# A change to a kernel

A Trainium2 kernel in Tile for eight cores. Each change is traced through the code before it is run; then its result is given, and at the end why.

## The inputs

From the reference program:

~~~python
kernel_name = 'mk_adaln_d1_jaxref_r2_a8e631'
~~~

The reference program's inputs, by name, type and shape, before any split over the cores:

~~~text
L0_attn_x: bfloat16 [2, 4096, 512]
L0_attn_time_maa_x: bfloat16 [512]
L0_attn_time_maa_wkvrg: bfloat16 [5, 512]
L0_attn_tm_w1: bfloat16 [512, 160]
L0_attn_tm_w2: bfloat16 [5, 32, 512]
L0_attn_time_decay: bfloat16 [512]
L0_attn_td_w1: bfloat16 [512, 64]
L0_attn_td_w2: bfloat16 [64, 512]
L0_attn_time_faaaa: bfloat16 [16, 32]
L0_attn_Wr: bfloat16 [512, 512]
L0_attn_Wk: bfloat16 [512, 512]
L0_attn_Wv: bfloat16 [512, 512]
L0_attn_Wg: bfloat16 [512, 512]
L0_attn_Wo: bfloat16 [512, 512]
L0_attn_ln_w: bfloat16 [512]
L0_attn_ln_b: bfloat16 [512]
L0_ffn_w_gate: bfloat16 [1408, 512]
L0_ffn_w_up: bfloat16 [1408, 512]
L0_ffn_w_down: bfloat16 [512, 1408]
L0_c: bfloat16 [2, 512]
L0_wmod: bfloat16 [512, 3072]
~~~

## The kernel

This version passes the check below.

~~~python
import contextlib
import numpy as np
import ml_dtypes
import concourse.bass as bass
from concourse import mybir
A = mybir.AluOpType
F = mybir.ActivationFunctionType
X = mybir.AxisListType.X
BF = mybir.dt.bfloat16
F16 = mybir.dt.float16
F32 = mybir.dt.float32
U16 = mybir.dt.uint16
I32 = mybir.dt.int32
LV = (16, 8, 4, 2)
def input_shard_spec():
    all8 = ("core_a", "core_b", "hbm")
    return {
        "L0_c": ("core_a", None),
        "L0_ffn_w_gate": (all8, None),
        "L0_ffn_w_up": (all8, None),
        "L0_ffn_w_down": (all8, None),
    }
def _decay_sums():
    m = np.zeros((128, 6, 128), np.float32)
    for c in range(4):
        for p in range(32):
            col = c * 32 + p
            for li, l in enumerate(LV):
                mid = (p // (2 * l)) * 2 * l + l
                lo, hi = (p + 1, mid) if p < mid else (mid, p)
                m[c * 32 + lo:c * 32 + hi, li, col] = 1
            m[c * 32:c * 32 + p, 4, col] = 1
            m[c * 32 + p + 1:c * 32 + 32, 5, col] = 1
    d = np.zeros((128, 4), np.float32)
    for c in range(4):
        d[c * 32:c * 32 + 32, c] = 1
    return np.concatenate([m.reshape(128, 768), d], axis=1).astype(ml_dtypes.bfloat16)
def _masks():
    s = np.arange(32)[:, None]
    t = np.arange(32)[None, :]
    ms = []
    for l in LV:
        ms.append(((s // (2 * l)) == (t // (2 * l))) & (s % (2 * l) < l) & (t % (2 * l) >= l))
    return np.tile(np.stack(ms, 1).astype(np.uint16), (4, 1, 1)).copy()
def _near_mask():
    s = np.arange(32)[:, None]
    t = np.arange(32)[None, :]
    m = (s == t) | ((t % 2 == 1) & (s == t - 1))
    return np.tile(m.astype(np.float32), (4, 1)).astype(ml_dtypes.bfloat16)
def _head_ones():
    m = np.zeros((128, 4), np.float32)
    for i in range(4):
        m[32 * i:32 * i + 32, i] = 1
    return m.astype(ml_dtypes.bfloat16)
def _core_table():
    t = np.zeros((8, 16), np.float32)
    for r in range(8):
        for j in range(3):
            t[r, j] = 1.0 if j < r % 4 else 0.0
        t[r, 8] = 0.0 if r % 4 == 0 else 1.0
        t[r, 9 + r // 4] = 1.0
    return t
def kernel(tc, ins, outs):
    nc = tc.nc
    V, S, G, T = nc.vector, nc.scalar, nc.gpsimd, nc.tensor
    g = lambda n: ins["L0_" + n]
    xf = g("attn_x")[:, :, :].rearrange("b t c -> (b t) c")
    outf = outs[0][:, :, :].rearrange("b t c -> (b t) c")
    t_sum = nc.inline_tensor(_decay_sums())
    t_mask = nc.inline_tensor(_masks())
    t_raw = nc.inline_tensor(_near_mask())
    t_ones = nc.inline_tensor(_head_ones())
    t_core = nc.inline_tensor(_core_table())
    t_id = nc.inline_tensor(np.eye(128).astype(ml_dtypes.bfloat16))
    pid = nc.sync.partition_id()
    def bc(ap, shape, axis):
        return ap.unsqueeze(axis).broadcast_to(shape)
    with tc.sbuf_pool(name="keep", bufs=1) as kp, contextlib.ExitStack() as stk:
        ident = kp.tile([128, 128], BF, name="ident")
        identh = kp.tile([128, 128], F16, name="identh")
        rows = kp.tile([40, 128], BF, name="rows")
        def rowload(i, ap, n):
            nc.scalar.dma_start(out=rows[i:i + n, :], in_=ap)
        rowload(0, g("c")[:, :].rearrange("o (k p) -> (o k) p", p=128), 4)
        nc.scalar.dma_start(out=ident[:], in_=t_id[:, :])
        rowload(4, g("attn_time_maa_x")[:].rearrange("(k p) -> k p", p=128), 4)
        rowload(8, g("attn_time_maa_wkvrg")[:, :].rearrange("f (k p) -> (f k) p", p=128), 20)
        rowload(28, g("attn_time_faaaa")[:, :].rearrange("(a b) c -> a (b c)", a=4), 4)
        rowload(32, g("attn_ln_w")[:].rearrange("(k p) -> k p", p=128), 4)
        rowload(36, g("attn_ln_b")[:].rearrange("(k p) -> k p", p=128), 4)
        xts = [kp.tile([128, 2, 512], BF, name=f"xt{q}") for q in range(4)]
        halo = kp.tile([1, 512], BF, name="halo")
        core = kp.tile([128, 16], F32, name="core")
        def xload(q):
            nc.sync.dma_start(out=xts[q][:],
                              in_=xf[bass.ds(pid * 1024 + q * 256, 256), :].rearrange("(g p) c -> p g c", p=128))
        V.tensor_copy(identh[:], ident[:])
        cb1 = kp.tile([128, 512], BF, name="cb1")
        sbb = kp.tile([128, 512], BF, name="sbb")
        gbb = kp.tile([128, 512], BF, name="gbb")
        wo = kp.tile([128, 4, 512], BF, name="wo")
        vec = kp.tile([128, 40], F32, name="vec")
        mhalf = kp.tile([128, 16], F32, name="mhalf")
        G.memset(mhalf[:], -0.5)
        rhat = kp.tile([128, 4, 1024], BF, name="rhat")
        vt = kp.tile([128, 8, 512], BF, name="vt")
        act = kp.tile([128, 8, 512], BF, name="act")
        g2 = kp.tile([128, 4, 1024], BF, name="g2")
        zst = [kp.tile([128, 4, 32, 9], F32, name=f"zst{q}") for q in range(4)]
        V.memset(zst[0][:, :, :, 0], 0.0)
        dch = kp.tile([128, 4, 32], F32, name="dch")
        cum = kp.tile([128, 4, 33], F32, name="cum")
        V.memset(cum[:, :, 0:1], 1.0)
        zer = kp.tile([128, 8], F32, name="zer")
        V.memset(zer[:], 0.0)
        fin = kp.tile([128, 132], F32, name="fin")
        fall = kp.tile([128, 8, 132], F32, name="fall")
        wsend = kp.tile([128, 2112], BF, name="wsend")
        lw = [kp.tile([128, 2, 512], BF, name=f"lw{q}") for q in range(4)]
        kT = [kp.tile([128, 4, 256], BF, name=f"kT{q}") for q in range(4)]
        rT = [kp.tile([128, 4, 256], BF, name=f"rT{q}") for q in range(4)]
        sums = kp.tile([128, 772], BF, name="sums")
        masks = kp.tile([128, 4, 32], U16, name="masks")
        nearm = kp.tile([128, 32], BF, name="nearm")
        ones = kp.tile([128, 4], BF, name="ones")
        onu = kp.tile([128, 4, 4], BF, name="onu")
        def quant(pool, src, P, nb, dst, eng_mul, tg=""):
            am = pool.tile([P, nb], F32, name="q_am" + tg)
            V.tensor_reduce(am[:], src, X, A.max, apply_absolute_value=True)
            sc = pool.tile([P, nb], F32, name="q_sc" + tg)
            V.tensor_scalar(sc[:], am[:], 16384.0 / 6.0, 16384.0 * 1e-12, A.mult, A.max)
            rs = pool.tile([P, nb], F32, name="q_rs" + tg)
            V.reciprocal(rs[:], sc[:])
            y = pool.tile([P, nb, 16], F16, name="q_y" + tg)
            eng_mul.tensor_tensor(y[:], src, bc(rs[:], [P, nb, 16], 2), A.mult)
            yf = y[:].rearrange("p a b -> p (a b)").bitcast(U16)
            V.tensor_scalar(yf, yf, 255.0, None, A.add)
            V.tensor_scalar(yf, yf, 0xFE00, None, A.bitwise_and)
            eng_mul.tensor_tensor(dst, y[:], bc(sc[:], [P, nb, 16], 2), A.mult)
        with tc.sbuf_pool(name="w1", bufs=1, reuse_waits="tile") as w1, \
                tc.psum_pool(name="pb", bufs=1, reuse_waits="tile") as pb, \
                tc.sbuf_pool(name="t2", bufs=2, reuse_waits="tile") as t2:
            def bank(shape=(128, 512), dt=F32, tg="x"):
                return pb.tile(list(shape), dt, name="b" + tg, tag="b" + tg, bufs={"x": 1, "m": 2, "p": 2, "z": 1, "e": 2}[tg])
            def wload(name, eng=nc.sync):
                t = w1.tile([128, 4, 512], BF, name="w_" + name)
                eng.dma_start(out=t[:], in_=g("attn_" + name)[:, :].rearrange("(k p) n -> p k n", p=128))
                return t
            def modload(j):
                t = w1.tile([128, 4, 512], BF, name="wm", bufs=2)
                nc.scalar.dma_start(out=t[:], in_=g("wmod")[:, j * 512:j * 512 + 512].rearrange("(k p) n -> p k n", p=128))
                return t
            xload(0)
            wmods = []
            for j in range(2):
                t = w1.tile([128, 4, 512], BF, name="wm", bufs=2)
                nc.sync.dma_start(out=t[:], in_=g("wmod")[:, j * 512:j * 512 + 512].rearrange("(k p) n -> p k n", p=128))
                wmods.append(t)
            nc.sync.dma_start(out=halo[:], in_=xf[bass.ds((pid * 1024 + 8191) % 8192, 1), :])
            nc.sync.dma_start(out=core[:], in_=t_core[bass.ds(pid, 1), :].broadcast_to([128, 16]))
            tw1 = w1.tile([128, 4, 160], BF, name="tw1")
            nc.sync.dma_start(out=tw1[:], in_=g("attn_tm_w1")[:, :].rearrange("(k p) n -> p k n", p=128))
            tw2 = w1.tile([128, 512], BF, name="tw2")
            nc.sync.dma_start(out=tw2[:], in_=g("attn_tm_w2")[0:4, :, :].rearrange("f a c -> (f a) c"))
            tw2b = w1.tile([32, 512], BF, name="tw2b")
            nc.sync.dma_start(out=tw2b[:], in_=g("attn_tm_w2")[4, :, :])
            td1 = w1.tile([128, 4, 64], BF, name="td1")
            nc.sync.dma_start(out=td1[:], in_=g("attn_td_w1")[:, :].rearrange("(k p) n -> p k n", p=128))
            td2 = w1.tile([65, 512], BF, name="td2")
            nc.sync.dma_start(out=td2[0:64, :], in_=g("attn_td_w2")[:, :])
            nc.sync.dma_start(out=td2[64:65, :], in_=g("attn_time_decay")[:].unsqueeze(0))
            wk = wload("Wk")
            wr = wload("Wr")
            xload(1)
            nc.sync.dma_start(out=sums[:], in_=t_sum[:, :])
            wv = wload("Wv")
            nc.sync.dma_start(out=masks[:], in_=t_mask[:, :, :])
            nc.sync.dma_start(out=nearm[:], in_=t_raw[:, :])
            wgt = wload("Wg")
            xload(2)
            xload(3)
            nc.sync.dma_start(out=wo[:], in_=g("attn_Wo")[:, :].rearrange("(k p) n -> p k n", p=128))
            nc.sync.dma_start(out=ones[:], in_=t_ones[:, :])
            pv = bank((128, 40), BF)
            T.transpose(pv[:], rows[:], ident[0:40, 0:40])
            V.tensor_copy(vec[:], pv[:])
            cT, maax, maa, uu = vec[:, 0:4], vec[:, 4:8], vec[:, 8:28], vec[:, 28:32]
            lnw, lnb = vec[:, 32:36], vec[:, 36:40]
            th = w1.tile([128, 4], F32, name="th")
            S.activation(th[:], cT, F.Tanh, scale=0.5)
            sc2 = w1.tile([128, 4], F32, name="sc2")
            V.scalar_tensor_tensor(sc2[:], th[:], 1.0, cT, A.add, A.mult)
            scb = w1.tile([128, 4, 128], BF, name="scb")
            V.tensor_scalar(scb[:], bc(sc2[:], [128, 4, 128], 2), 0.5, None, A.mult)
            pm = bank((128, 8))
            for j in range(8):
                for k in range(4):
                    T.matmul(pm[:, j:j + 1], lhsT=wmods[j // 4][:, k, (j % 4) * 128:(j % 4) * 128 + 128],
                             rhs=scb[:, k, 0:1], start=(k == 0), stop=(k == 3), skip_group_check=True)
            sa = w1.tile([128, 4], F32, name="sa")
            ca = w1.tile([128, 4], F32, name="ca")
            V.tensor_copy(sa[:], pm[:, 0:4])
            V.tensor_scalar(ca[:], pm[:, 4:8], 1.0, None, A.add)
            V.tensor_tensor(onu[:], bc(ones[:], [128, 4, 4], 1), bc(uu, [128, 4, 4], 2), A.mult)
            tw1x = w1.tile([128, 4, 160], BF, name="tw1x")
            G.tensor_tensor(tw1x[:], tw1[:], bc(maax, [128, 4, 160], 2), A.mult)
            def value_weights():
                wvs = w1.tile([128, 4, 16], F32, name="wvs")
                V.tensor_reduce(wvs[:], wv[:].rearrange("p k (h v) -> p k h v", v=32), X, A.add)
                V.tensor_scalar(wvs[:], wvs[:], 1.0 / 32, None, A.mult)
                G.tensor_tensor(wv[:].rearrange("p k (h v) -> p (k h) v", v=32),
                                wv[:].rearrange("p k (h v) -> p (k h) v", v=32),
                                bc(wvs[:].rearrange("p k h -> p (k h)"), [128, 64, 32], 2), A.subtract)
            def modulation_rows():
                gab = t2.tile([128, 512], BF, name="gab", tag="tg")
                for j, dst in ((3, sbb), (4, cb1), (2, gab), (5, gbb)):
                    wm2 = modload(j)
                    p = bank()
                    for k in range(4):
                        T.matmul(p[:], lhsT=scb[:, k, :], rhs=wm2[:, k, :], start=(k == 0), stop=(k == 3))
                    if j == 3:
                        S.copy(dst[:], p[:])
                    elif j == 4:
                        S.add(dst[:], p[:], 1.0)
                    else:
                        vv = t2.tile([128, 512], F32, name="ww")
                        S.copy(vv[:], p[:])
                        ab = t2.tile([128, 512], BF, name="ab", tag="tg")
                        S.activation(ab[:], p[:], F.Abs)
                        V.tensor_scalar(vv[:], vv[:], 0.0, 0.5, A.is_ge, A.subtract)
                        V.scalar_tensor_tensor(dst[:], ab[:], 0.25, vv[:], A.max, A.mult)
                G.tensor_tensor(wo[:], wo[:], bc(gab[:], [128, 4, 512], 1), A.mult)
                G.tensor_scalar(gbb[:], gbb[:], 2.0, None, A.mult)
            wq = [w1.tile([88, 2, 512], BF, name=f"wq{m}") for m in range(2)]
            wdq = w1.tile([64, 1408], BF, name="wdq")
            def ffn_quant():
                for m, nm in ((0, "gate"), (1, "up")):
                    wg_r = w1.tile([88, 2, 512], BF, name="wg_r", tag="wraw")
                    nc.scalar.dma_start(out=wg_r[:], in_=g("ffn_w_" + nm)[:, :].rearrange("(a p) c -> p a c", p=88))
                    quant(w1, wg_r[:].rearrange("p b (n z) -> p (b n) z", z=16), 88, 64,
                          wq[m][:].rearrange("p b (n z) -> p (b n) z", z=16), G, "w")
                wd_r = w1.tile([64, 1408], BF, name="wd_r", tag="wraw")
                nc.scalar.dma_start(out=wd_r[:], in_=g("ffn_w_down")[:, :])
                quant(w1, wd_r[:].rearrange("p (n z) -> p n z", z=16), 64, 88,
                      wdq[:].rearrange("p (n z) -> p n z", z=16), G, "w")
            def ffn_transposes():
                for m in range(2):
                    for k in range(4):
                        p = bank((128, 176), BF, tg="x")
                        for a in range(2):
                            T.transpose(p[:, a * 88:a * 88 + 88], wq[m][:, a, k * 128:k * 128 + 128], ident[0:88, 0:88])
                        S.copy(wsend[:, m * 704 + k * 176:m * 704 + k * 176 + 176], p[:])
                for k0, k1 in ((0, 6), (6, 11)):
                    p = bank((128, 64 * (k1 - k0)), BF)
                    for k in range(k0, k1):
                        T.transpose(p[:, (k - k0) * 64:(k - k0) * 64 + 64], wdq[:, k * 128:k * 128 + 128], ident[0:64, 0:64])
                    S.copy(wsend[:, 1408 + k0 * 64:1408 + k1 * 64], p[:])
            def ln_stats(src, n, P=128):
                st = t2.tile([P, n, 6], F32, name=f"st{P}")
                mv = t2.tile([P, n, 2], F32, name=f"mv{P}")
                for i in range(n):
                    V.bn_stats(st[:, i, :], src(i))
                for i in range(n):
                    V.bn_aggr(mv[:, i, :], st[:, i, :])
                ve = t2.tile([P, n], F32, name=f"ve{P}")
                G.tensor_scalar(ve[:], mv[:, :, 1], 1e-5, None, A.add)
                rstd = t2.tile([P, n], F32, name=f"rstd{P}")
                G.tensor_tensor(rstd[:], ve[:], mhalf[0:P, 0:n], A.pow)
                return mv, rstd
            def halo_column(dst):
                mv, rstd = ln_stats(lambda i: halo[:], 1, 1)
                hn = t2.tile([1, 512], F16, name="hn", tag="tg")
                V.tensor_scalar(hn[:], halo[:], mv[:, 0, 0:1], rstd[:, 0:1], A.subtract, A.mult)
                ph = bank((128, 4))
                for ct in range(4):
                    T.matmul(ph[:, ct:ct + 1], lhsT=hn[:, ct * 128:ct * 128 + 128], rhs=identh[0:1, 0:1],
                             start=True, stop=True, skip_group_check=True)
                hc = w1.tile([128, 4], F32, name="hc")
                V.tensor_tensor(hc[:], ph[:], ca[:], A.mult)
                V.tensor_tensor(hc[:], hc[:], sa[:], A.add)
                V.tensor_scalar(dst, hc[:], core[:, 8:9], None, A.mult)
            class Q:
                pass
            def front(q, prev):
                o = Q()
                mv, rstd = ln_stats(lambda i: xts[q][:, i, :], 2)
                xn = t2.tile([128, 2, 512], F16, name="xn")
                for i in range(2):
                    V.tensor_scalar(xn[:, i, :], xts[q][:, i, :], mv[:, i, 0:1], rstd[:, i:i + 1], A.subtract, A.mult)
                hT = t2.tile([128, 4, 258], F16, name="hT")
                if prev is None:
                    halo_column(hT[:, :, 1])
                else:
                    G.tensor_copy(hT[:, :, 1], prev.hT[:, :, 257])
                for cp in range(2):
                    pt = bank((128, 2, 256), F16)
                    for c2 in range(2):
                        ct = 2 * cp + c2
                        for i in range(2):
                            T.transpose(pt[:, c2, i * 128:i * 128 + 128], xn[:, i, ct * 128:ct * 128 + 128], identh[:])
                    for c2 in range(2):
                        ct = 2 * cp + c2
                        S.activation(hT[:, ct, 2:258], pt[:, c2, :], F.Identity, scale=ca[:, ct:ct + 1], bias=sa[:, ct:ct + 1])
                o.hT, o.hh = hT, hT[:, :, 2:258]
                sx = t2.tile([128, 4, 256], F16, name="sx")
                o.ins = V.tensor_tensor(sx[:], hT[:, :, 1:257], o.hh, A.subtract)
                o.sx = sx
                o.mA = t2.tile([128, 256], F16, name="mA")
                o.mB = t2.tile([32, 256], F16, name="mB")
                for dst, c0, c1 in ((o.mA, 0, 128), (o.mB, 128, 160)):
                    p = bank((c1 - c0, 256))
                    for k in range(4):
                        T.matmul(p[:], lhsT=tw1[:, k, c0:c1], rhs=o.hh[:, k, :], start=(k == 0), stop=False)
                    for k in range(4):
                        T.matmul(p[:], lhsT=tw1x[:, k, c0:c1], rhs=sx[:, k, :], start=False, stop=(k == 3))
                    S.activation(dst[:], p[:], F.Tanh)
                return o
            def mix(o, f, direct, adder):
                dl = t2.tile([128, 4, 256], F16, name="dl")
                for cp in range(2):
                    p = bank((128, 2, 256), tg="m")
                    for c2 in range(2):
                        ct = 2 * cp + c2
                        if f < 4:
                            T.matmul(p[:, c2, :], lhsT=tw2[32 * f:32 * f + 32, ct * 128:ct * 128 + 128],
                                     rhs=o.mA[32 * f:32 * f + 32, :], start=True, stop=True, skip_group_check=True)
                        else:
                            T.matmul(p[:, c2, :], lhsT=tw2b[:, ct * 128:ct * 128 + 128], rhs=o.mB[:],
                                     start=True, stop=True, skip_group_check=True)
                    for c2 in range(2):
                        ct = 2 * cp + c2
                        bias = maa[:, f * 4 + ct:f * 4 + ct + 1]
                        if direct:
                            V.scalar_tensor_tensor(dl[:, ct, :], p[:, c2, :], bias, o.sx[:, ct, :], A.add, A.mult)
                        else:
                            S.activation(dl[:, ct, :], p[:, c2, :], F.Identity, bias=bias)
                if not direct:
                    V.tensor_tensor(dl[:], dl[:], o.sx[:], A.mult)
                xm = t2.tile([128, 4, 256], F16, name="xm")
                adder.tensor_tensor(xm[:], dl[:], o.hh, A.add)
                return xm
            def proj_w(q, o):
                xw = mix(o, 0, False, V)
                p = bank((64, 256), tg="p")
                for k in range(4):
                    T.matmul(p[:], lhsT=td1[:, k, :], rhs=xw[:, k, :], start=(k == 0), stop=(k == 3))
                tw = t2.tile([65, 256], F16, name="tw")
                G.memset(tw[64:65, :], 1.0)
                S.activation(tw[0:64, :], p[:], F.Tanh)
                for i in range(2):
                    p = bank(tg="p")
                    T.matmul(p[:], lhsT=tw[:, i * 128:i * 128 + 128], rhs=td2[:], start=True, stop=True)
                    ww = t2.tile([128, 512], F32, name="ww")
                    V.tensor_scalar(ww[:], p[:], 30.0, None, A.min)
                    S.activation(lw[q][:, i, :], ww[:], F.Exp)
            def proj(w, xm, t):
                for cp in range(2):
                    p = bank((128, 2, 256), tg="p")
                    for c2 in range(2):
                        ct = 2 * cp + c2
                        for k in range(4):
                            T.matmul(p[:, c2, :], lhsT=w[:, k, ct * 128:ct * 128 + 128], rhs=xm[:, k, :],
                                     start=(k == 0), stop=(k == 3), skip_group_check=True)
                    S.copy(t[:, 2 * cp:2 * cp + 2, :], p[:])
            def proj_k(q, o):
                proj(wk, mix(o, 1, False, V), kT[q])
            def proj_r(q, o):
                proj(wr, mix(o, 3, True, V), rT[q])
                for i in range(2):
                    V.tensor_tensor(rhat[:, :, q * 256 + i * 128:q * 256 + i * 128 + 128], rT[q][:, :, i * 128:i * 128 + 128],
                                    o.ep[i][:, 0], A.mult)
            def proj_v(q, o):
                xv = mix(o, 2, True, V)
                for i in range(2):
                    p = bank(tg="p")
                    for k in range(4):
                        T.matmul(p[:], lhsT=xv[:, k, i * 128:i * 128 + 128], rhs=wv[:, k, :], start=(k == 0), stop=(k == 3))
                    S.copy(vt[:, 2 * q + i, :], p[:])
            def proj_g(q, o):
                xg = mix(o, 4, False, V)
                for cp in range(2):
                    p = bank((128, 2, 256), tg="p")
                    for c2 in range(2):
                        ct = 2 * cp + c2
                        for k in range(4):
                            T.matmul(p[:, c2, :], lhsT=wgt[:, k, ct * 128:ct * 128 + 128], rhs=xg[:, k, :],
                                     start=(k == 0), stop=(k == 3), skip_group_check=True)
                    tg = t2.tile([128, 2, 256], BF, name="tg")
                    S.activation(tg[:], p[:], F.Tanh, scale=0.5)
                    V.scalar_tensor_tensor(g2[:, 2 * cp:2 * cp + 2, q * 256:q * 256 + 256], tg[:], 1.0, p[:], A.add, A.mult)
            def decays(q, o):
                o.ep, o.kt = [], []
                for i in range(2):
                    ep = t2.tile([128, 2, 4, 128], BF, name="ep", bufs=4)
                    for cp in range(2):
                        p = bank((128, 2, 2, 128), tg="e")
                        for c2 in range(2):
                            ct = 2 * cp + c2
                            T.matmul(p[:, c2], lhsT=lw[q][:, i, ct * 128:ct * 128 + 128], rhs=sums[:, 512:768],
                                     start=True, stop=True, skip_group_check=True)
                        S.activation(ep[:, :, 2 * cp:2 * cp + 2, :].rearrange("p a c t -> p c a t"), p[:], F.Exp, scale=-1.0)
                    kh = t2.tile([128, 4, 128], BF, name="kh")
                    V.tensor_tensor(kh[:], kT[q][:, :, i * 128:i * 128 + 128], ep[:, 1], A.mult)
                    p = bank((128, 512), BF, tg="e")
                    for ct in range(4):
                        T.transpose(p[:, ct * 128:ct * 128 + 128], kh[:, ct, :], ident[:])
                    kt = t2.tile([128, 512], BF, name="kt", bufs=4)
                    S.copy(kt[:], p[:])
                    o.ep.append(ep)
                    o.kt.append(kt)
            def states(q, o):
                pd = bank((128, 4, 8), tg="e")
                for i in range(2):
                    for ct in range(4):
                        T.matmul(pd[:, ct, 4 * i:4 * i + 4], lhsT=lw[q][:, i, ct * 128:ct * 128 + 128],
                                 rhs=sums[:, 768:772], start=True, stop=True, skip_group_check=True)
                c0 = 8 * q
                S.activation(dch[:, :, c0:c0 + 8], pd[:], F.Exp, scale=-1.0)
                zt = zst[q]
                for j in range(4):
                    zq = bank((128, 256), tg="z")
                    for i in range(2):
                        for hg in range(4):
                            for h in range(4):
                                f0 = hg * 128 + h * 32
                                T.matmul(zq[32 * h:32 * h + 32, i * 128 + hg * 32:i * 128 + hg * 32 + 32],
                                         lhsT=o.kt[i][32 * j:32 * j + 32, f0:f0 + 32],
                                         rhs=vt[32 * j:32 * j + 32, 2 * q + i, f0:f0 + 32],
                                         start=True, stop=True, skip_group_check=True)
                    S.copy(zt[:].rearrange("p h v c -> p c (h v)")[:, 1 + j:9:4],
                           zq[:].rearrange("p (c x) -> p c x", c=2))
                if q:
                    V.tensor_copy(zt[:, :, :, 0], zst[q - 1][:, :, :, 8])
                dx = t2.tile([128, 4, 32, 9], F32, name="dx", bufs=1)
                G.memset(dx[:, :, :, 0], 0.0)
                G.tensor_copy(dx[:, :, :, 1:9], bc(dch[:, :, c0:c0 + 8], [128, 4, 32, 8], 2))
                fl = lambda t: t[:].rearrange("p h v c -> p (h v c)")
                V.tensor_tensor_scan(fl(zt), fl(dx), fl(zt), 0.0, A.mult, A.add)
                for ct in range(4):
                    V.tensor_tensor_scan(cum[:, ct, c0 + 1:c0 + 9], dch[:, ct, c0:c0 + 8], zer[:],
                                         cum[:, ct, c0:c0 + 1], A.mult, A.add)
            def head(q, o):
                proj_w(q, o)
                proj_k(q, o)
                if q == 0:
                    value_weights()
            f0 = front(0, None)
            head(0, f0)
            f1 = front(1, f0)
            decays(0, f0)
            proj_v(0, f0)
            states(0, f0)
            head(1, f1)
            proj_r(0, f0)
            proj_g(0, f0)
            with tc.issue_after(f1.ins.ins):
                ffn_quant()
            f2 = front(2, f1)
            decays(1, f1)
            proj_v(1, f1)
            states(1, f1)
            head(2, f2)
            proj_r(1, f1)
            proj_g(1, f1)
            f3 = front(3, f2)
            modulation_rows()
            decays(2, f2)
            proj_v(2, f2)
            head(3, f3)
            states(2, f2)
            proj_r(2, f2)
            decays(3, f3)
            proj_v(3, f3)
            states(3, f3)
            V.tensor_copy(fin[:, 0:128].rearrange("p (h v) -> p h v", h=4), zst[3][:, :, :, 8])
            V.tensor_copy(fin[:, 128:132], cum[:, :, 32])
            with tc.collective(replica_groups=[list(range(8))], shared_outs=[fall[:]], sems=1) as cc:
                inc = cc.remote_dma_broadcast_einops(fall[:], fin[:], remote_sem=cc.sems[0], repeat="R p f -> S p R f")
                cc.wait_inc(cc.sems[0], inc, acquire=[fall[:]])
            proj_r(3, f3)
            ffn_transposes()
            proj_g(2, f2)
            proj_g(3, f3)
        s1 = stk.enter_context(tc.sbuf_pool(name="s1", bufs=1, reuse_waits="tile"))
        wall = s1.tile([128, 8, 2112], BF, name="wall")
        x1s = [s1.tile([128, 512], BF, name=f"x1{i}") for i in range(8)]
        hqs = [s1.tile([128, 512], BF, name=f"hq{i}") for i in range(8)]
        with tc.sbuf_pool(name="s2", bufs=2, reuse_waits="tile") as s2, \
                tc.psum_pool(name="pz", bufs=1, reuse_waits="tile") as pz, tc.psum_pool(name="pe", bufs=1, reuse_waits="tile") as pe:
            cs3 = s2.tile([128, 3, 132], F32, name="cs3", bufs=1)
            V.tensor_scalar(cs3[:], fall[:, 0:3, :], core[:, 9:10], None, A.mult)
            V.scalar_tensor_tensor(cs3[:], fall[:, 4:7, :], core[:, 10:11], cs3[:], A.mult, A.add)
            dm = s2.tile([128, 3, 4], F32, name="dm", bufs=1)
            V.tensor_scalar(dm[:], cs3[:, :, 128:132], 1.0, None, A.subtract)
            V.tensor_tensor(dm[:], dm[:], bc(core[:, 0:3], [128, 3, 4], 2), A.mult)
            V.tensor_scalar(dm[:], dm[:], 1.0, None, A.add)
            sin = s2.tile([128, 4, 32], F32, name="sin", bufs=1)
            c3 = lambda j: cs3[:, j, 0:128].rearrange("p (h v) -> p h v", h=4)
            V.tensor_scalar(sin[:], c3(0), core[:, 0:1], None, A.mult)
            for j in range(1, 3):
                V.tensor_tensor(sin[:], sin[:], bc(dm[:, j, :], [128, 4, 32], 2), A.mult)
                V.scalar_tensor_tensor(sin[:], c3(j), core[:, j:j + 1], sin[:], A.mult, A.add)
            sib = s2.tile([128, 4, 128], BF, name="sib", bufs=1)
            V.memset(sib[:], 0.0)
            for i in range(4):
                V.tensor_copy(sib[32 * i:32 * i + 32, :, 32 * i:32 * i + 32], sin[32 * i:32 * i + 32])
            sbd = [s2.tile([128, 4, 4, 128], BF, name=f"sbd{z}", bufs=1) for z in range(2)]
            for t in sbd:
                G.memset(t[:].rearrange("p c h v -> p (c h v)").bitcast(F32), 0.0)
            with tc.collective(replica_groups=[list(range(8))], shared_outs=[wall[:]], sems=1) as cc:
                inc = cc.remote_dma_broadcast_einops(wall[:], wsend[:], remote_sem=cc.sems[0], repeat="R p f -> S p R f")
                cc.wait_inc(cc.sems[0], inc, acquire=[wall[:]])
            near = [[s2.tile([128, 4, 128], BF, name=f"{n}{z}", bufs=1) for n in ("p0e", "p0o", "p1")] for z in range(2)]
            for t in near[0] + near[1]:
                G.memset(t[:].rearrange("p a b -> p (a b)").bitcast(F32), 0.0)
            def bank(shape=(128, 512), dt=F32, tg="e"):
                return pe.tile(list(shape), dt, name="z" + tg, tag="z" + tg, bufs=2 if tg == "e" else 1)
            def rsqrt(x, n):
                r = s2.tile([128, n], F32, name="rsq_r")
                u = s2.tile([128, n], F32, name="rsq_u")
                V.tensor_scalar(r[:].bitcast(I32), x[:].bitcast(I32), 1, None, A.logical_shift_right)
                V.tensor_scalar(r[:].bitcast(I32), r[:].bitcast(I32), -1, 0x5F3759DF, A.mult, A.add)
                for _ in range(2):
                    V.scalar_tensor_tensor(u[:], r[:], -0.5, r[:], A.mult, A.mult)
                    V.tensor_tensor(u[:], u[:], x[:], A.mult)
                    V.scalar_tensor_tensor(r[:], u[:], 1.5, r[:], A.add, A.mult)
                return r
            levs = {}
            def scores(gi):
                q, pr = gi // 2, gi % 2
                tk = pr * 128
                kk, rr = kT[q][:, :, tk:tk + 128], rT[q][:, :, tk:tk + 128]
                e = s2.tile([128, 4, 4, 128], BF, name="e")
                for ct in range(4):
                    p = bank((128, 4, 128), tg="e")
                    T.matmul(p[:], lhsT=lw[q][:, pr, ct * 128:ct * 128 + 128], rhs=sums[:, 0:512], start=True, stop=True)
                    S.activation(e[:, :, ct, :], p[:], F.Exp, scale=-1.0)
                p0e, p0o, p1 = near[gi % 2]
                ev, od = slice(0, 128, 2), slice(1, 128, 2)
                G.tensor_tensor(p0e[:, :, ev], kk[:, :, ev], rr[:, :, ev], A.mult)
                G.tensor_tensor(p0o[:, :, od], kk[:, :, od], rr[:, :, od], A.mult)
                G.tensor_tensor(p1[:, :, ev], kk[:, :, ev], rr[:, :, od], A.mult)
                c = bank((128, 4, 2, 4), tg="e")
                for hg in range(4):
                    T.matmul(c[:, hg, 0, :], lhsT=p0e[:, hg, :], rhs=onu[:, hg, :], start=True, stop=True, skip_group_check=True)
                    T.matmul(c[:, hg, 1, :], lhsT=p0o[:, hg, :], rhs=onu[:, hg, :], start=True, stop=False, skip_group_check=True)
                    T.matmul(c[:, hg, 1, :], lhsT=p1[:, hg, :], rhs=ones[:], start=False, stop=True, skip_group_check=True)
                cs = s2.tile([128, 16, 2], BF, name="cs")
                S.copy(cs[:].rearrange("p (h i) z -> p h i z", i=4), c[:].rearrange("p h z i -> p h i z"))
                av = act[:, gi, :].rearrange("p (h b z) -> p h b z", h=16, z=2)
                G.tensor_tensor(av, nearm[:].rearrange("p (b z) -> p b z", z=2).unsqueeze(1).broadcast_to([128, 16, 16, 2]),
                                cs[:].unsqueeze(2).broadcast_to([128, 16, 16, 2]), A.mult)
                Ls = levs[gi] = []
                for li, l in enumerate(LV):
                    L = s2.tile([128, 4, 128], BF, name=f"L{li}")
                    sp = lambda ap: ap.rearrange("p c (b z) -> p c b z", z=2 * l)
                    V.tensor_tensor(sp(L[:])[:, :, :, 0:l], sp(kk)[:, :, :, 0:l], sp(e[:, li])[:, :, :, 0:l], A.mult)
                    V.tensor_tensor(sp(L[:])[:, :, :, l:2 * l], sp(rr)[:, :, :, l:2 * l], sp(e[:, li])[:, :, :, l:2 * l], A.mult)
                    Ls.append(L)
            def grams(gi):
                Ls = levs.pop(gi)
                z = pz.tile([128, 4, 512], F32, name="q", tag="q")
                for li in range(4):
                    for hg in range(4):
                        for j in range(4):
                            for i in range(4):
                                x = Ls[li][32 * i:32 * i + 32, hg, 32 * j:32 * j + 32]
                                T.matmul(z[32 * j:32 * j + 32, i, 128 * li + 32 * hg:128 * li + 32 * hg + 32],
                                         lhsT=x, rhs=x, start=True, stop=True, skip_group_check=True)
                av = act[:, gi, :].rearrange("p (h i t) -> p i h t", i=4, h=4)
                for li in range(4):
                    V.copy_predicated(av, masks[:, li, :].unsqueeze(1).unsqueeze(1).broadcast_to([128, 4, 4, 32]),
                                      z[:, :, li * 128:li * 128 + 128].rearrange("p i (h t) -> p i h t", h=4))
            def stage_y(gi):
                y = bank(tg="y")
                sb = sbd[gi % 2]
                for i in range(4):
                    S.copy(sb[32 * i:32 * i + 32, :, :, 32 * i:32 * i + 32],
                           zst[gi // 2][32 * i:32 * i + 32, :, :, 4 * (gi % 2):4 * (gi % 2) + 4].rearrange("p h v c -> p c h v"))
                rin = s2.tile([128, 4, 4, 32], BF, name="rin")
                gin = G.tensor_tensor(rin[:], rhat[:, :, gi * 128:gi * 128 + 128].rearrange("p h (c t) -> p h c t", t=32),
                                bc(cum[:, :, 4 * gi:4 * gi + 4], [128, 4, 4, 32], 3), A.mult)
                for i in range(4):
                    for hg in range(4):
                        c0 = hg * 128 + i * 32
                        for j in range(4):
                            T.matmul(y[32 * j:32 * j + 32, c0:c0 + 32],
                                     lhsT=act[32 * j:32 * j + 32, gi, hg * 128 + i * 32:hg * 128 + i * 32 + 32],
                                     rhs=vt[32 * j:32 * j + 32, gi, c0:c0 + 32],
                                     start=(i == 0 and hg == 0), stop=False, skip_group_check=True)
                for hg in range(4):
                    for j in range(4):
                        T.matmul(y[32 * j:32 * j + 32, hg * 128:hg * 128 + 128],
                                 lhsT=rhat[:, hg, gi * 128 + 32 * j:gi * 128 + 32 * j + 32], rhs=sb[:, j, hg, :],
                                 start=False, stop=False, skip_group_check=True)
                for hg in range(4):
                    T.matmul(y[:, hg * 128:hg * 128 + 128],
                             lhsT=rin[:, hg].rearrange("p c t -> p (c t)"), rhs=sib[:, hg, :],
                             start=False, stop=True, skip_group_check=True)
                sq = s2.tile([128, 512], BF, name="sq")
                S.activation(sq[:], y[:], F.Square)
                ss = s2.tile([128, 16], F32, name="ss")
                V.tensor_reduce(ss[:], sq[:].rearrange("p (h v) -> p h v", v=32), X, A.add)
                sv = s2.tile([128, 16], F32, name="sv")
                V.tensor_scalar(sv[:], ss[:], 1.0 / 32, 1e-5, A.mult, A.add)
                rs16 = rsqrt(sv, 16)
                yn = s2.tile([128, 512], BF, name="yn")
                yi[:] = [gin, V.tensor_tensor(yn[:].rearrange("p (h v) -> p h v", v=32), y[:].rearrange("p (h v) -> p h v", v=32),
                                bc(rs16[:], [128, 16, 32], 2), A.mult)]
                return yn
            def stage_o(gi, yn):
                p = bank((128, 4, 128), BF, tg="o")
                for ct in range(4):
                    T.transpose(p[:, ct, :], yn[:, ct * 128:ct * 128 + 128], ident[:])
                yT = s2.tile([128, 4, 128], BF, name="yT")
                for ct in range(4):
                    S.activation(yT[:, ct, :], p[:, ct, :], F.Identity, scale=lnw[:, ct:ct + 1], bias=lnb[:, ct:ct + 1])
                V.tensor_tensor(yT[:], yT[:], g2[:, :, gi * 128:gi * 128 + 128], A.mult)
                o = bank(tg="o")
                for ct in range(4):
                    T.matmul(o[:], lhsT=yT[:, ct, :], rhs=wo[:, ct, :], start=(ct == 0), stop=False)
                T.matmul(o[:], lhsT=ident[:], rhs=xts[gi // 2][:, gi % 2, :], start=False, stop=True)
                x1 = x1s[gi]
                S.copy(x1[:], o[:])
                st = s2.tile([128, 6], F32, name="st_b")
                mv = s2.tile([128, 2], F32, name="mv_b")
                V.bn_stats(st[:], x1[:])
                V.bn_aggr(mv[:], st[:])
                ve = s2.tile([128, 1], F32, name="ve_b")
                G.tensor_scalar(ve[:], mv[:, 1:2], 1e-5, None, A.add)
                rs = s2.tile([128, 1], F32, name="rs_b")
                G.tensor_tensor(rs[:], ve[:], mhalf[:, 0:1], A.pow)
                h2 = s2.tile([128, 512], F16, name="h2")
                V.tensor_scalar(h2[:], x1[:], mv[:, 0:1], rs[:, 0:1], A.subtract, A.mult)
                V.tensor_tensor(h2[:], h2[:], cb1[:], A.mult)
                V.tensor_tensor(h2[:], h2[:], sbb[:], A.add)
                hq = hqs[gi]
                quant(s2, h2[:].rearrange("p (n z) -> p n z", z=16), 128, 32,
                      hq[:].rearrange("p (n z) -> p n z", z=16), G, "h")
            yn, yi = {}, []
            scores(0)
            for s in range(10):
                if s < 8:
                    grams(s)
                if 1 <= s < 9:
                    yn[s - 1] = stage_y(s - 1)
                if s < 7:
                    scores(s + 1)
                if s >= 2:
                    stage_o(s - 2, yn.pop(s - 2))
        with tc.sbuf_pool(name="s3", bufs=2, reuse_waits="tile") as s2, \
                tc.psum_pool(name="pg", bufs=4, reuse_waits="tile") as pg, tc.psum_pool(name="pf", bufs=1, reuse_waits="tile") as pf:
            def trp(n, tg, bufs=1):
                return pf.tile([128, n, 128], BF, name="trp" + tg, tag="trp" + tg, bufs=bufs)
            def stage_gu(gi):
                p = trp(4, "h")
                for ct in range(4):
                    T.transpose(p[:, ct, :], hqs[gi][:, ct * 128:ct * 128 + 128], ident[:])
                hqT = s2.tile([128, 4, 128], BF, name="hqT")
                S.copy(hqT[:], p[:])
                hid = s2.tile([128, 1408], BF, name="hid")
                for c in range(4):
                    pgt = pg.tile([128, 352], F32, name="gu", tag="gu")
                    put = pg.tile([128, 352], F32, name="gu", tag="gu")
                    for k in range(4):
                        T.matmul(pgt[:].rearrange("p (r n) -> p r n", r=2), lhsT=hqT[:, k, :],
                                 rhs=wall[:, 2 * c:2 * c + 2, k * 176:k * 176 + 176], start=(k == 0), stop=(k == 3))
                    for k in range(4):
                        T.matmul(put[:].rearrange("p (r n) -> p r n", r=2), lhsT=hqT[:, k, :],
                                 rhs=wall[:, 2 * c:2 * c + 2, 704 + k * 176:704 + k * 176 + 176],
                                 start=(k == 0), stop=(k == 3))
                    sl = s2.tile([128, 352], BF, name="sl")
                    S.activation(sl[:], pgt[:], F.Silu)
                    V.tensor_tensor(hid[:, c * 352:c * 352 + 352], sl[:], put[:], A.mult)
                hd = s2.tile([128, 1408], BF, name="hd", bufs=3)
                quant(s2, hid[:].rearrange("p (n z) -> p n z", z=16), 128, 88,
                      hd[:].rearrange("p (n z) -> p n z", z=16), G, "d")
                return hd
            def stage_dn(gi, hd):
                hdT = s2.tile([128, 11, 128], BF, name="hdT")
                for a, b in ((0, 6), (6, 11)):
                    p = trp(b - a, "d", 2)
                    for k in range(a, b):
                        T.transpose(p[:, k - a, :], hd[:, k * 128:k * 128 + 128], ident[:])
                    S.copy(hdT[:, a:b, :], p[:])
                o = pf.tile([128, 512], F32, name="d", tag="d")
                for k in range(11):
                    T.matmul(o[:].rearrange("p (r n) -> p r n", r=8), lhsT=hdT[:, k, :],
                             rhs=wall[:, :, 1408 + k * 64:1408 + k * 64 + 64], start=(k == 0), stop=False)
                T.matmul(o[:], lhsT=ident[:], rhs=x1s[gi][:], start=False, stop=True)
                xo = s2.tile([128, 512], BF, name="xo")
                S.copy(xo[:], o[:])
                og = s2.tile([128, 8, 512], BF, name="og", bufs=2)
                with tc.collective(replica_groups=[list(range(8))], shared_outs=[og[:]], sems=1) as cc:
                    inc = cc.remote_dma_broadcast_einops(og[:], xo[:], remote_sem=cc.sems[0],
                                                         repeat="R p f -> S p R f")
                    cc.wait_inc(cc.sems[0], inc, acquire=[og[:]])
                nc.sync.dma_start(out=outf.rearrange("(r a p) c -> p r a c", r=8, p=128)[:, :, gi, :], in_=og[:])
            wdv = wall[:, :, 1408:2112].rearrange("p r (k n) -> p k r n", n=64)
            hd = {}
            for s in range(9):
                if s < 8:
                    hd[s] = stage_gu(s)
                if s == 0:
                    for k in range(11):
                        V.tensor_tensor(wdv[:, k], wdv[:, k], gbb[:].rearrange("p (r n) -> p r n", n=64), A.mult)
                if s:
                    stage_dn(s - 1, hd.pop(s - 1))
~~~

## The check

Each version is built for the chip and then run in the instruction-level simulator with its race detector on. The run must end, and the outputs must be finite and agree with the reference within bounds. A version can fail by a data race, a semaphore race, a deadlock, NaN or inf, wrong values, a read of memory that it has not written, or a refusal by the build. The simulator fills memory that was never written with NaN and refuses most reads of bytes that still belong to an earlier tile. Tile gives a tile its slot at its first write; tiles of one tag take their slots in the order in which the code first writes them, while other ready work may be reordered; a deadlock over slots is found when the kernel is built. The race detector takes semaphore waits and drains, with what follows from them, as order. Queue order serves between TensorE's matmuls and transposes, except in the row-tile case below; on another engine it does not order a compute instruction's write after an earlier compute instruction's read, whatever the distance. It also counts as data races, when nothing orders them, two engines on one PSUM bank and 32-partition quadrant, reads included; two matmuls from different row tiles of one tiling mode into one bank and quadrant; and two Pool instructions in which different Q7 cores both read or both write the same 16 partitions, the cores being counted from each operand's start partition. A wait on an engine's compute instruction covers its earlier compute instructions. Most reads of SBUF or PSUM bytes last written under another tensor's name are refused, padding included.

## Change 1, to the kernel above

~~~diff
--- before.py
+++ after.py
@@ -559,18 +559,17 @@
                     Ls.append(L)
             def grams(gi):
                 Ls = levs.pop(gi)
-                z = pz.tile([128, 4, 512], F32, name="q", tag="q")
                 for li in range(4):
+                    z = pz.tile([128, 512], F32, name="q", tag="q", bufs=3)
                     for hg in range(4):
                         for j in range(4):
                             for i in range(4):
                                 x = Ls[li][32 * i:32 * i + 32, hg, 32 * j:32 * j + 32]
-                                T.matmul(z[32 * j:32 * j + 32, i, 128 * li + 32 * hg:128 * li + 32 * hg + 32],
+                                T.matmul(z[32 * j:32 * j + 32, 128 * hg + 32 * i:128 * hg + 32 * i + 32],
                                          lhsT=x, rhs=x, start=True, stop=True, skip_group_check=True)
-                av = act[:, gi, :].rearrange("p (h i t) -> p i h t", i=4, h=4)
-                for li in range(4):
-                    V.copy_predicated(av, masks[:, li, :].unsqueeze(1).unsqueeze(1).broadcast_to([128, 4, 4, 32]),
-                                      z[:, :, li * 128:li * 128 + 128].rearrange("p i (h t) -> p i h t", h=4))
+                    V.copy_predicated(act[:, gi, :].rearrange("p (h t) -> p h t", t=32),
+                                      masks[:, li, :].unsqueeze(1).broadcast_to([128, 16, 32]),
+                                      z[:].rearrange("p (h t) -> p h t", t=32))
             def stage_y(gi):
                 y = bank(tg="y")
                 sb = sbd[gi % 2]
~~~

### Trace

1. The diff has one hunk, in `grams`.
   - The four-bank tile `z = pz.tile([128, 4, 512], ...)`, made once per call, goes.
   - A one-bank tile `[128, 512]` F32, tag `q`, `bufs=3`, is made per level `li`.
   - The matmul output changes from `z[32j.., i, 128*li + 32*hg ..]` to `z[32j.., 128*hg + 32*i ..]`. The index `i` no longer picks a bank; it picks columns.
   - `V.copy_predicated` moves inside the `li` loop, with 3-D views `p (h t)` over `act`, the mask and `z`.

2. PSUM space. The `z` tile is 512 × 4 = 2048 bytes per partition, one bank. Tag `q` takes 3 banks; `pe` holds `ze` 2, `zy` 1, `zo` 1. The sum is 3 + 4 = 7 of 8 banks, where before it was 4 + 4 = 8. Space fits.

3. Do the new views address the same elements? The old view of `act` was `(h i t)` with i=4, h=4, so element (hg, i, t) sat at 128*hg + 32*i + t. The new `z` column is 128*hg + 32*i + t, and `act` viewed as `(h t)` with t=32 has h = 4*hg + i, the same offset. For hg=0, i=0 the column is 0; for hg=2, i=1 it is 288; for hg=3, i=3 it ends at 512. The mask `masks[:, li, :]` is [128, 32], `unsqueeze(1)` gives [128, 1, 32], and the broadcast gives [128, 16, 32], matching both others. Only one tensor operand, `z`, lies in PSUM. Values and shapes agree.

4. Is every element of `z` written before the predicated copy reads it? hg, j, i each run over 0..3: 64 matmuls, each 32 partitions by 32 columns, covering 4 quadrants × 512 columns. Coverage is complete. Each matmul carries `start=True` and stands alone, so clearing the bits of the bank and quadrant discards no partial sum: only bits are cleared, and data written earlier stays.

5. Slot rotation: level 0 takes slot 0, level 1 slot 1, level 2 slot 2, and level 3 needs slot 0 again, so it waits for level 0's copy. That copy needs level 0's matmuls, the loaded `masks` and `act[:, gi, :]` written by `G.tensor_tensor(av, ...)` in `scores(gi)`, which is issued earlier. The wait chain is acyclic, and the copies write `act` in order on the one Vector queue under Tile's tracked dependencies. No deadlock appears.

6. Which row tiles write one bank? The operands are `x = Ls[li][32 * i:32 * i + 32, hg, 32 * j:32 * j + 32]` for both sides, so K = 32 and the operands start at partition 32*i: row tile i. M = 32 and the output starts at partition 32*j: column tile j. First trips at li=0, hg=0, j=0:
   - i=0 is tile (0, 0), writing partitions 0..31, columns 0..31 of the bank.
   - i=1 is tile (32, 0), writing partitions 0..31, columns 32..63 of the same bank.
   - i=2 and i=3 are tiles (64, 0) and (96, 0), into the same bank and quadrant, columns 64..127.

   A middle trip, hg=2, j=1, repeats this in quadrant 1, as does the last, hg=3, j=3, in quadrant 3.

7. Does anything order these four? They are consecutive TensorE instructions of one tile with no other engine between them. The Trainium skill's PSUM page says that different row tiles may not access the same bank at the same time and that software must synchronize them; two such writes of one tiling mode into one bank and quadrant raise a collision. Its TensorE page shows matmuls in distinct row groups running concurrently, starting about 4 ns apart. Queue order therefore does not serve, and the disjoint columns do not help. Tile leaves two TensorE instructions in queue order only, so it adds no wait. The removed layout gave row tile i its own bank `z[.., i, ..]`, which kept these writes apart.

8. Contrast with similar code elsewhere. In `states`, `zq` is filled by row tile j alone, with `S.copy` draining it before the single `z` slot is reused for the next j. In `stage_y`, the act products pair row tile j with quadrant j, so different row tiles land in different quadrants. Neither arrangement covers the new `grams` matmuls, where one quadrant receives four row tiles.

9. Weighing: space, shapes, coverage and slots hold. The values would be right in isolation. The unordered pair is present in the first `grams(0)`, from li=0, hg=0, j=0 between i=0 and i=1, on every schedule. The forecast is a data race reported as a PSUM bank conflict between row tiles.

Verdict before the run: it fails with a data race (chance of passing: 3 in 100).

### Result

The version failed with a data race.

~~~text
concourse.bass_interp.WorkerRaceCondition: Worker process crashed during simulation: 1 (exit code 1), 2 (exit code 1), 3 (exit code 1), 4 (exit code 1), 6 (exit code 1), 7 (exit code 1), 8 (exit code 1)
Worker 1 raised bass_rust.PsumBankConflict: PSUM bank conflict (core 0): PE WRITE(q_2164) and the earlier PE WRITE(q_2164) both use PSUM bank 0, partitions 0-31, and nothing orders them: the earlier instruction is PE instruction #2240 and engine PE is only synchronized with PE instructions through #2232. PSUM collision: two Tensor Engine matmuls from different row tiles (stationary operands at SBUF partitions 0 and 32, tiling mode 32x32) write the same PSUM bank quadrant (partitions 0-31 and 0-31) without ordering. The PE array runs different row tiles of one tiling mode concurrently; on trn2  [cut]
Prior Instruction I-2165 :  PE Matmult out=[dt.float32@q_2164_set:[[512, 32], [1, 32]]] in=[dt.bfloat16@L0_2152_set:[[512, 32], [1, 32]], dt.bfloat16@L0_2152_set:[[512, 32], [1, 32]]] start_tensor_calc=True stop_tensor_calc=True tile_size=(32, 32) tile_position=(0, 0) ldweights=False  layer=timed_kernel
Current Instruction I-2166 :  PE Matmult out=[dt.float32@q_2164_set+32:[[512, 32], [1, 32]]] in=[dt.bfloat16@L0_2152_set+16384:[[512, 32], [1, 32]], dt.bfloat16@L0_2152_set+16384:[[512, 32], [1, 32]]] start_tensor_calc=True stop_tensor_calc=True tile_size=(32, 32) tile_position=(32, 0) ldweights=False  layer=timed_kernel
Prior Instruction Traceback:
File "kernel.py", line 643, in kernel
grams(s)
File "kernel.py", line 568, in grams
T.matmul(z[32 * j:32 * j + 32, 128 * hg + 32 * i:128 * hg + 32 * i + 32],
Fi
~~~

## Trying a fix

Steps 6 and 7 found it: I-2165 at tile_position (0, 0) and I-2166 at (32, 0) both write bank 0, partitions 0-31, of q_2164; PE is synchronized only through #2232, before #2240. A repair must give each one-bank tile a single row tile i.

~~~diff
--- before.py
+++ after.py
@@ -560,15 +560,16 @@
             def grams(gi):
                 Ls = levs.pop(gi)
-                for li in range(4):
+                av = act[:, gi, :].rearrange("p (h i t) -> p i h t", i=4, h=4)
+                for i in range(4):
                     z = pz.tile([128, 512], F32, name="q", tag="q", bufs=3)
-                    for hg in range(4):
-                        for j in range(4):
-                            for i in range(4):
+                    for li in range(4):
+                        for hg in range(4):
+                            for j in range(4):
                                 x = Ls[li][32 * i:32 * i + 32, hg, 32 * j:32 * j + 32]
-                                T.matmul(z[32 * j:32 * j + 32, 128 * hg + 32 * i:128 * hg + 32 * i + 32],
+                                T.matmul(z[32 * j:32 * j + 32, 128 * li + 32 * hg:128 * li + 32 * hg + 32],
                                          lhsT=x, rhs=x, start=True, stop=True, skip_group_check=True)
-                    V.copy_predicated(act[:, gi, :].rearrange("p (h t) -> p h t", t=32),
-                                      masks[:, li, :].unsqueeze(1).broadcast_to([128, 16, 32]),
-                                      z[:].rearrange("p (h t) -> p h t", t=32))
+                    for li in range(4):
+                        V.copy_predicated(av[:, i], masks[:, li, :].unsqueeze(1).broadcast_to([128, 4, 32]),
+                                          z[:, li * 128:li * 128 + 128].rearrange("p (h t) -> p h t", t=32))
             def stage_y(gi):
                 y = bank(tg="y")
~~~

Each live z holds one row tile, with four column tiles in four quadrants. The fourth z reuses the first slot only after Vector's copies, which wait for its matmuls, so reuse by another row tile is ordered. PSUM stays at 3 + 4 = 7 banks. All 64 blocks per tile cover its 512 columns. The predicated copies rise from 4 to 16 with [128, 4, 32] views; view handling or longer-held L tiles are the remaining small risks. Chance of passing: 90 in 100.

The patched version passed the check.

The run confirms that the race is gone and that 7 banks and the reuse of three slots build. The patched version was not run on a chip. The patch cures the fault but gives up the single flattened copy per level: each tile now waits for all four levels. "A repair must give each one-bank tile a single row tile i" is too strong: one row tile per quadrant suffices, as in `stage_y`, or a wait between them.

## Why change 1 failed

The deciding rule, in the message and the Trainium skill's PSUM page, is that different row tiles of one mode may not write one bank and quadrant unordered. In the passing kernel index i of `z[128, 4, 512]` gave each row tile its own bank. The fault is real on the chip too: that page measured error 1004 from 4 fp32 columns per matmul upward, and these have 32.

The trace in hindsight. The forecast was right. Step 6 decided it by reading the row tile from the operands and the quadrant from the output, and its first pair is the pair in the message. Step 7 correctly found no order between them. Recounted: step 2, 3 + 2 + 1 + 1 = 7 banks; step 3, column 288 for hg=2, i=1; step 4, 64 matmuls of 32 × 32 fill 128 × 512. The failing version was built and was simulated as far as this pair, so its space fitted and its slots did not deadlock. The patched version keeps the three-slot `q` tag but fills each tile per i instead of per level, with four predicated copies per tile, and passes.

To carry over. When a PSUM tile of small matmuls is packed into fewer banks, take the row tile from each operand's start partition and check that no two row tiles of one mode write the same bank and quadrant without a wait between them; disjoint columns and queue order do not separate them.
